# Scatter of the gated expert rows to the DRAM row table: bounds limit and accumulating write

A Trainium2 kernel in raw Bass, reviewed for correctness before it was run.

## The reference

~~~python
import numpy as np
import jax
import jax.numpy as jnp
def _softmax(x, axis=-1):
    return jax.nn.softmax(x, axis=axis)
def _gelu(x):
    return jax.nn.gelu(x, approximate=True)
def _silu(x):
    return jax.nn.silu(x)
def _sigmoid(x):
    return jax.nn.sigmoid(x)
def _layernorm(x, axis=-1, eps=1e-05):
    m = jnp.mean(x, axis=axis, keepdims=True)
    v = jnp.var(x, axis=axis, keepdims=True)
    return (x - m) / jnp.sqrt(v + eps)
def _scatter_add(tgt, idx, src, axis=0):
    return tgt.at[idx].add(src)
def _segment_sum(src, seg, n):
    return jax.ops.segment_sum(src, seg, n)
kernel_name = 'mk_vit_tower_d1_tok_img768_r4_a660a4'
def setup_inputs(seed: int=0):
    np.random.seed(seed)
    _w = jnp.asarray
    def _rec_inputs():
        import jax
        import jax.numpy as jnp
        _rk = jax.random.key(seed)
        x = -0.00016672 + 0.999947 * jax.random.normal(jax.random.fold_in(_rk, 1), (64, 3, 96, 96), jnp.float32)
        return x
    x = _rec_inputs()
    def _L0_tok_setup():
        import jax, jax.numpy as jnp
        import numpy as np
        P = 16
        EMBED_DIM = 192
        key = jax.random.key(seed)
        k1, k2 = jax.random.split(key)
        x = jax.random.normal(k1, (64, 3, 96, 96), dtype=jnp.float32)
        W = jax.random.normal(k2, (3 * P * P, EMBED_DIM), dtype=jnp.float32) * (1.0 / np.sqrt(3 * P * P))
        return {'x': x, 'W': W}
    _L0_tok_all = _L0_tok_setup()
    _L0_tok_in = {k: v for k, v in _L0_tok_all.items() if k in ('W',)}
    del _L0_tok_all
    def _L0_attn_setup():
        import jax, jax.numpy as jnp
        import numpy as np
        import math
        N_EMBED = 192
        N_HEAD = 12
        BLOCK_SIZE = 512
        B, T = (4, 512)
        key = jax.random.key(seed)
        ks = jax.random.split(key, 5)
        x = jax.random.normal(ks[0], (B, T, N_EMBED), dtype=jnp.float32)
        s = 1.0 / math.sqrt(N_EMBED)
        W_attn = jax.random.uniform(ks[1], (3 * N_EMBED, N_EMBED), minval=-s, maxval=s, dtype=jnp.float32)
        b_attn = jax.random.uniform(ks[2], (3 * N_EMBED,), minval=-s, maxval=s, dtype=jnp.float32)
        W_o = jax.random.uniform(ks[3], (N_EMBED, N_EMBED), minval=-s, maxval=s, dtype=jnp.float32)
        b_o = jax.random.uniform(ks[4], (N_EMBED,), minval=-s, maxval=s, dtype=jnp.float32)
        return {'x': x, 'W_attn': W_attn, 'b_attn': b_attn, 'W_o': W_o, 'b_o': b_o}
    _L0_attn_all = _L0_attn_setup()
    _L0_attn_in = {k: v for k, v in _L0_attn_all.items() if k in ('W_attn', 'b_attn', 'W_o', 'b_o')}
    del _L0_attn_all
    def _L0_ffn_setup():
        import jax, jax.numpy as jnp
        import numpy as np
        E, C, F, K = (8, 192, 768, 2)
        key = jax.random.key(seed)
        k0, k1, k2, k3 = jax.random.split(key, 4)
        B, T = (8, 512)
        return {'x': jax.random.normal(k0, (B, T, C), jnp.float32), 'router_w': jax.random.normal(k1, (E, C), jnp.float32) * 0.02, 'w1': jax.random.normal(k2, (E, C, F), jnp.float32) * 0.02, 'b1': jnp.zeros((E, F), jnp.float32), 'w2': jax.random.normal(k3, (E, F, C), jnp.float32) * 0.02, 'b2': jnp.zeros((E, C), jnp.float32)}
    _L0_ffn_all = _L0_ffn_setup()
    _L0_ffn_in = {k: v for k, v in _L0_ffn_all.items() if k in ('router_w', 'w1', 'b1', 'w2', 'b2')}
    del _L0_ffn_all
    return {'x': x, 'L0_tok_W': _L0_tok_in['W'], 'L0_attn_W_attn': _L0_attn_in['W_attn'], 'L0_attn_b_attn': _L0_attn_in['b_attn'], 'L0_attn_W_o': _L0_attn_in['W_o'], 'L0_attn_b_o': _L0_attn_in['b_o'], 'L0_ffn_router_w': _L0_ffn_in['router_w'], 'L0_ffn_w1': _L0_ffn_in['w1'], 'L0_ffn_b1': _L0_ffn_in['b1'], 'L0_ffn_w2': _L0_ffn_in['w2'], 'L0_ffn_b2': _L0_ffn_in['b2']}
def reference(x, L0_tok_W, L0_attn_W_attn, L0_attn_b_attn, L0_attn_W_o, L0_attn_b_o, L0_ffn_router_w, L0_ffn_w1, L0_ffn_b1, L0_ffn_w2, L0_ffn_b2):
    import jax
    import jax.numpy as jnp
    def _L0_tok_ref(x, W):
        import jax, jax.numpy as jnp
        import numpy as np
        P = 16
        EMBED_DIM = 192
        B, C, H, Wd = x.shape
        xp = x.reshape(B, C, H // P, P, Wd // P, P)
        xp = jnp.transpose(xp, (0, 2, 4, 3, 5, 1))
        xp = xp.reshape(B, H // P * (Wd // P), P * P * C)
        return jnp.einsum('bnd,de->bne', xp, W)
    def _L0_attn_ref(x, W_attn, b_attn, W_o, b_o):
        import jax, jax.numpy as jnp
        import numpy as np
        import math
        N_EMBED = 192
        N_HEAD = 12
        BLOCK_SIZE = 512
        B, T = (4, 512)
        Bsz, Tlen, C = x.shape
        hd = C // N_HEAD
        qkv = x @ W_attn.T + b_attn
        q, k, v = jnp.split(qkv, 3, axis=2)
        q = q.reshape(Bsz, Tlen, N_HEAD, hd).transpose(0, 2, 1, 3)
        k = k.reshape(Bsz, Tlen, N_HEAD, hd).transpose(0, 2, 1, 3)
        v = v.reshape(Bsz, Tlen, N_HEAD, hd).transpose(0, 2, 1, 3)
        att = jnp.einsum('bhqd,bhkd->bhqk', q, k) * (1.0 / math.sqrt(hd))
        causal = jnp.tril(jnp.ones((Tlen, Tlen), dtype=bool))
        att = jnp.where(causal[None, None], att, -jnp.inf)
        att = jax.nn.softmax(att, axis=-1)
        y = jnp.einsum('bhqk,bhkd->bhqd', att, v)
        y = y.transpose(0, 2, 1, 3).reshape(Bsz, Tlen, C)
        return y @ W_o.T + b_o
    def _L0_ffn_ref(x, router_w, w1, b1, w2, b2):
        import jax, jax.numpy as jnp
        import numpy as np
        E, C, F, K = (8, 192, 768, 2)
        B, T, Cc = x.shape
        flat = x.reshape(-1, Cc)
        logits = flat @ router_w.T
        probs = jax.nn.softmax(logits.astype(jnp.float32), axis=-1)
        top_w, top_i = jax.lax.top_k(probs, K)
        top_w = (top_w / top_w.sum(-1, keepdims=True)).astype(x.dtype)
        out = jnp.zeros_like(flat)
        for e in range(E):
            w_e = jnp.sum(top_w * (top_i == e), axis=-1)[:, None]
            h = jax.nn.gelu(flat @ w1[e] + b1[e], approximate=False)
            out = out + w_e * (h @ w2[e] + b2[e])
        return out.reshape(B, T, Cc)
    h = _L0_tok_ref(x, L0_tok_W)
    h = h + _L0_attn_ref(_layernorm(h, axis=-1), L0_attn_W_attn, L0_attn_b_attn, L0_attn_W_o, L0_attn_b_o)
    h = h + _L0_ffn_ref(_layernorm(h, axis=-1), L0_ffn_router_w, L0_ffn_w1, L0_ffn_b1, L0_ffn_w2, L0_ffn_b2)
    return h
_drawn_inputs = setup_inputs
def setup_inputs(seed=0):
    import zlib
    import numpy as np
    out = dict(_drawn_inputs(seed))
    spreads = {'L0_ffn_b1': (0.0, 0.374), 'L0_ffn_b2': (0.0, 0.1)}
    factors = {}
    for name, (base, spread) in spreads.items():
        noise = np.random.default_rng([zlib.crc32(name.encode()), seed]).standard_normal(out[name].shape)
        drawn = base * np.exp(spread * noise) if base else spread * noise
        out[name] = jnp.asarray(drawn.astype(out[name].dtype))
    for name, factor in factors.items():
        out[name] = (out[name] * factor).astype(out[name].dtype)
    return out
~~~

## The kernel before

This version passed the check below.

Parts that the change does not touch are left out, as marked.

~~~python
from contextlib import ExitStack
import numpy as np
import concourse.bass as bass
from concourse import mybir
F32 = mybir.dt.float32
F16 = mybir.dt.float16
BF16 = mybir.dt.bfloat16
U32 = mybir.dt.uint32
ALU = mybir.AluOpType
ACT = mybir.ActivationFunctionType
AX = mybir.AxisListType
B, CIN, IMG, PATCH = 64, 3, 96, 16
SIDE = IMG // PATCH
T = SIDE * SIDE
C, HEADS = 192, 12
HD = C // HEADS
E, F = 8, 768
DTOK = CIN * PATCH * PATCH
KT = DTOK // 128
TI = 3
TT = TI * T
NT = -(-B // TI)
HC = C // 2
HCP = 112
CA, CB = 128, C - 128
CX = CB + 2
HH = HEADS // 2
GH = 3
NG = HEADS // GH
KEYS = GH * T
GC = GH * HD
VD = HD + 1
VG = NG * VD
WQKV = 2 * C + GH * VG
FC = F // 128
LAST = B * T - (NT - 1) * TT
TOPK = 2
ST_ = 128
NS = TOPK * B * T // ST_ + E - 1
GAP, SECOND, ROW = C, C + 1, C + 2
SPARE = NS * ST_
EARLY = 12
FULL = -(-(EARLY * TT * TOPK - E * (ST_ - 1)) // ST_)
TILES = [(0, EARLY), (EARLY, NT)]
COUNTED = [EARLY, NT]
STEPS = [FULL, NS - FULL]
OUTSIDE = 8192.0
CODED = 2048 // TT
CODES = 2 * TOPK
S_X, S_W = 2.0 ** 8, 2.0 ** 10
S_XW = S_X * S_W
S_Q, S_V, S_P, S_G = 2.0 ** 6, 2.0 ** 8, 2.0 ** 12, 2.0 ** 6
EPS = 1e-5
PRODUCTS = [(0, 0), (0, 1), (1, 0)]
LAST_COLUMN = 2 * 127
LOW_A = C + CB
BLOCKS = (0, LOW_A, CA)
HIGH_A, LOWER_A, BOTH_B, HIGH_B_ONES = range(4)
UP_PRODUCTS = [(0, 0, HIGH_A), (0, 0, LOWER_A), (1, 0, HIGH_A), (0, 1, BOTH_B), (1, 1, HIGH_B_ONES)]
ROUTER_PRODUCTS = UP_PRODUCTS[:4] + [(1, 1, BOTH_B)]
FETCHED = 7
# ... lines 62 to 64 left out
def build(nc, xt, wtok, wqkv, wo, wr, b1, w1, w2, idf, idh, selq, causal, kmask, eid,
# ... lines 66 to 68 left out
    with ctx:
        def sb(name, shape, dt=F32):
            return ctx.enter_context(nc.sbuf_tensor(name, shape, dt))
        def sem(name):
            return ctx.enter_context(nc.semaphore(name))
        HS = sb("H", [128, NT * C])
        H = HS[0:TT, :]
        XRING, VRING, XSLOTS, WSLOTS = 4, 4, 8, 3
        XN = sb("XN", [128, XRING * 4 * TT], F16)
# ... lines 78 to 81 left out
        ST = sb("ST", [TT, 2 * NT * 6])
        MEAN, VAR, DM, LNV, HV, RS = [sb(n, [TT, 2 * NT]) for n in ("MEAN", "VAR", "DM", "LNV", "HV", "RS")]
        SCALE = sb("SCALE", [128, 1])
        EPSV = sb("EPSV", [TT, 1])
        ONE = sb("ONE", [2, 128], F16)
        IDF = sb("IDF", [128, 128])
        IDH = sb("IDH", [128, 128], F16)
        SELQ = sb("SELQ", [T, 128], BF16)
        CAUS = sb("CAUS", [T, T], BF16)
        KM = sb("KM", [HC, 2])
        EID = sb("EID", [TT, E])
        WA = [sb(f"WA{p}", [HC + 1, 2 * WQKV], F16) for p in "hl"]
        WO = [sb(f"WO{p}", [HC + 1, 2 * C], F16) for p in "hl"]
        WR = [sb(f"WR{p}", [128, 2 * E], F16) for p in "hl"]
        WSTG = sb("WSTG", [128, WSLOTS * F])
        XW = KT * TT
        REG = sb("REG", [128, NT * ROW + TOPK * NT * E + NT * E // 2 + 8 * NT + 2 * EARLY * E + FULL * (E - 1)])
        XHL = REG[:, 4 * XW:6 * XW].bitcast(F16)
        XS = [REG[:, n * XW:(n + 1) * XW] for n in range(4)]
        XS += [W1[1][:, 2 * (E * F - n * XW):2 * (E * F - (n - 1) * XW)].bitcast(F32) for n in range(XSLOTS - 4, 0, -1)]
        RB = REG[0:TT, 0:NT * ROW]
        RBH = RB.bitcast(F16)
        KROW = 2 * 2 * TT
        KBR = sb("KBR", [128, 1500])
        KB = KBR[0:HC, 0:2 * KROW]
        WT = [W2[0][:, E * W2E - (2 - p) * KT * C:E * W2E - (1 - p) * KT * C] for p in range(2)]
# ... lines 108 to 112 left out
        YO = [after(C) for _ in range(2)]
        EXPF, EXPI, LATE, FOUND, ANY, ISFIRST, UNUSED, TWICE, SOURCE, TARGET = [[None, None] for _ in range(10)]
# ... lines 115 to 120 left out
        LATE, UNUSED = after(TOPK * STEPS[1]), after(STEPS[1])
        cut[0] = 2 * KROW
        dispatch(0)
        BEFORE = after(64).bitcast(F16)[0:TT]
        ONES = after(64).bitcast(F16)[0:TT]
        IOTA = after(64).bitcast(F16)[0:TT]
        TILENO, CODE, SPAREROW, REAL = after(NS), after(TOPK * NT)[0:TT], after(NS), after(1)[0:TT]
        GATE = after(NS)
        SUMS = after(4 * 2 * E)
        CUM = [[SUMS[:, (2 * p + n) * 2 * E:(2 * p + n + 1) * 2 * E] for n in range(2)] for p in range(2)]
        LIMIT = [after(2 * E) for _ in range(2)]
        PASS = [after(2 * E), None]
        TAKEN, SHIFT = after(E), after(E)
        CNTI = [after(E).bitcast(I32) for _ in range(2)]
        DW = TI * (TT + T)
        PTR = sb("PTR", [128, 2 * NG * DW])
        PT = [PTR[0:KEYS, p * NG * DW:(p + 1) * NG * DW].bitcast(F16) for p in range(2)]
        SMALL = [(wtok, WT, 128, KT * C), (wqkv, WA, HC + 1, 2 * WQKV), (wo, WO, HC + 1, 2 * C), (wr, WR, 128, 2 * E),
# ... lines 139 to 145 left out
        G = WSTG[:, 0:2 * F]
        GP = [PTR[:, p * NG * DW:p * NG * DW + F].bitcast(F16) for p in range(2)]
        XRS = 4
        XR = [REG[:, n * ROW:(n + 1) * ROW] for n in range(XRS)]
# ... lines 150 to 154 left out
        XF = [sb(f"XF{n}", [TT, 2 * C]) for n in (1, 2)]
        XP = sb("XP", [TT, 2 * 2 * C], F16)
        QMX = sb("QM", [128, 2 * 2 * DW])
        QM = QMX[0:HC, :]
        YM = QMX[:, 0:4 * ST_].bitcast(F16)
        VP = sb("VP", [TT, VRING * GH * 2 * VG], F16)
        VB = sb("VB", [KEYS, VRING * TI * GH * 2 * VG], F16)
        LG = sb("LG", [TT, NT * E])
        MX = sb("MX", [TT, 2 * HEADS])
        PR = sb("PR", [TT, 2 * HEADS * T])
        RD = sb("RD", [TT, 2 * HEADS])
        YF = sb("YF", [TT, 2 * C])
        YP = sb("YP", [TT, 2 * 2 * C], F16)
        YT = sb("YT", [128, 2 * 4 * ST_], F16)
        XT = sb("XT", [128, 2 * 3 * TT], F16)
# ... lines 170 to 173 left out
        OH = beside(TOPK * NT * E)[0:TT]
        CHOSEN = beside(NT * E // 2).bitcast(F16)[0:TT]
        RT = beside(8 * NT)[0:TT]
        room = beside(2 * EARLY * E + FULL * (E - 1))
        SAME, REST = room[0:TT, 0:EARLY * E], room[0:TT, EARLY * E:2 * EARLY * E]
        PASSED = [room[:, 2 * EARLY * E:], room[:, 0:STEPS[1] * (E - 1)]]
        OWN = [XF[0][:, 0:TOPK * EARLY * E], WSTG[0:TT, 2 * F:2 * F + TOPK * NT * E]]
        SLOTS, BEYOND = [[XF[0][:, (TOPK + n) * EARLY * E:(TOPK + n + 1) * EARLY * E],
                          WSTG[0:TT, 2 * F + (TOPK + n) * NT * E:2 * F + (TOPK + n + 1) * NT * E]] for n in range(2)]
        SLOTF, HIGH, LOW, SLOTI, BITS = [[room[0:TT, n * TOPK * EARLY:(n + 1) * TOPK * EARLY], PR[:, n * TOPK * NT:(n + 1) * TOPK * NT]]
                                         for n in range(5)]
        SLOTI, BITS = [[ap.bitcast(U32) for ap in aps] for aps in (SLOTI, BITS)]
        LOW[1] = LOW[1][:, 0:TOPK * (NT - EARLY)]
        AT_HIGH = [XP[:, 0:TOPK * EARLY * (STEPS[0] + 1)], VB[0:TT, 0:TOPK * NT * (STEPS[1] + 1)]]
        later = (NT - EARLY) * ST_ // 2
        AT_LOW = [[XN[0:TT, 0:EARLY * ST_], VP[:, 0:EARLY * ST_]],
                  [PTR[0:TT, k * NG * DW + NG * DW // 2:k * NG * DW + NG * DW // 2 + later].bitcast(F16) for k in range(TOPK)]]
        PSA = ctx.enter_context(nc.psum_tensor("PSA", [128, 8 * 512], F32))
# ... lines 192 to 222 left out
        up_mm, gelu_done, gh_done, gl_done, down_mm, y_done = [sem(n) for n in ("up_mm", "gelu_done", "gh_done", "gl_done", "down_mm", "y_done")]
        y_stored = [sem(f"y_stored{u}") for u in range(2)]
        parts_in, summed, out_stored = [sem(f"parts_in{n}") for n in range(len(BATCHES))], sem("summed"), sem("out_stored")
        CONSTS = [(IDF, idf), (IDH, idh), (SELQ, selq), (CAUS, causal), (KM, kmask), (EID, eid)]
        LATER = [(REAL, real), (BEFORE, before), (TILENO, tileno), (IOTA, iota), (CODE, codes), (SPAREROW, spare)]
        CHOICE = [13, 14]
        GATES = [n + 4 for n in CHOICE]
        FILLS = 12
        V_IN = 16 * TI * GH
        RELOADS = 6
        READY = [(3, 6), (5, 10)]
        BY_POOL = 16
# ... lines 235 to 265 left out
        PIECES = 2 * E
        PROJ, ROUT = 208, 448
# ... lines 268 to 275 left out
        FIRST_NORM, GROUP, DRAIN = 8, 4, 3
        EMBEDDED = {11: -6, 13: -5, 15: -4, 17: -3, 19: -2, 21: -1}
# ... lines 278 to 289 left out
        NORMS = [(0, FIRST_NORM), (FIRST_NORM, NT)]
# ... lines 291 to 315 left out
        def _(sp):
# ... lines 317 to 382 left out
            for n in range(RELOADS):
                sp.wait_ge(y_done, FULL + 3 + 3 * n)
                a, b = [m * (B * T // 128 // RELOADS) * C for m in (n, n + 1)]
                sp.dma_start(HS[:, a:b], hrows[0:B * T, :].rearrange("(p j) c -> p (j c)", p=128)[:, a:b]).then_inc(h_in, 16)
            for u in range(2):
                sp.wait_ge(y_stored[u], 16 * ((NS + 1 - u) // 2))
            parts = yrows[0:TOPK * B * T, :].rearrange("(p j k) c -> p (j k c)", p=128, k=TOPK)
            for n, (at, tokens, home) in enumerate(BATCHES):
                sp.dma_start(home, parts[:, 2 * at * C:2 * (at + tokens) * C]).then_inc(parts_in[n], 16)
            for n, (at, tokens, home) in enumerate(BATCHES):
                sp.wait_ge(summed, 2 * n + 2)
                sp.dma_start(out.rearrange("(p j) c -> p (j c)", p=128)[:, at * C:(at + tokens) * C],
                             HS[:, at * C:(at + tokens) * C]).then_inc(out_stored, 16)
            sp.wait_ge(out_stored, 16 * len(BATCHES))
        @block.gpsimd
        def _(gp):
            fills = [(EPSV[:, :], EPS / S_X ** 2), (ONE[:, :], S_G), (SCALE[:, :], S_W), (XN[HC:HC + 1, :], 0.0),
                     (XN[HC:HC + 1, :].rearrange("p (t c) -> p t c", t=XRING)[:, :, 0:2 * TT], S_X),
                     (YT[HC:HC + 1, :], 0.0), (YT[HC:HC + 1, :].rearrange("p (t c) -> p t c", t=2)[:, :, 0:2 * ST_], S_X)]
            fills.append((QM[:, :], 0.0))
            fills += [(VB[:, :].bitcast(F32), 0.0), (PTR[:, :], 0.0), (ONES, 1.0), (SUMS, 0.0)]
            for n, (dst, value) in enumerate(fills):
                need(gp, consts_set, n)
                nc.gpsimd.memset(dst, value).then_inc(consts_set, 1)
            def norm1_row(t):
                need(gp, rs_done, 1 if t < FIRST_NORM else 2)
                need(gp, n1_lo, t - 1)
                nc.gpsimd.tensor_scalar(two(XF[0], t, C), htile(t), MEAN[:, t:t + 1], RS[:, t:t + 1],
                                        ALU.subtract, ALU.mult).then_inc(n1_row, 1)
            def norm1_low(t):
                need(gp, n1_hi, t + 1)
                xp = two(XP, t, 2 * C)
                nc.gpsimd.tensor_tensor(xp[:, C:2 * C], two(XF[0], t, C), xp[:, 0:C], ALU.subtract).then_inc(n1_lo, 1)
            def norm2_row(t):
                need(gp, rs_done, group(t) + 1)
                need(gp, n2_lo, 2 * t - 2)
                nc.gpsimd.tensor_scalar(two(XF[1], t, C), htile(t), MEAN[:, NT + t:NT + t + 1], RS[:, NT + t:NT + t + 1],
                                        ALU.subtract, ALU.mult).then_inc(n2_row, 1)
            def norm2_low(t):
                need(gp, n2_hi, t + 1)
                x = two(XF[1], t, C)
                nc.gpsimd.tensor_tensor(rows2(t, C, CB), x[:, CA:C], rows2(t, CA, CB), ALU.subtract).then_inc(n2_lo, 1)
                nc.gpsimd.tensor_tensor(rows2(t, LOW_A, CA), x[:, 0:CA], rows2(t, 0, CA), ALU.subtract).then_inc(n2_lo, 1)
            def y_low(t):
                need(gp, yh_done, t + 1)
                yp = two(YP, t, 2 * C)
                nc.gpsimd.tensor_tensor(yp[:, C:2 * C], two(YF, t, C), yp[:, 0:C], ALU.subtract).then_inc(yl_done, 1)
            for i in range(-6, NT):
                if has(i + 5):
                    norm1_low(i + 5)
                for t in norm2_at(i - 1):
                    norm2_low(t)
                if has(i - 1):
                    y_low(i - 1)
                if has(i + 6):
                    norm1_row(i + 6)
                for t in norm2_at(i):
                    if t < BY_POOL:
                        norm2_row(t)
            def gather_rows(s):
                p, n = part(s)
                if n == 0:
                    gp.wait_ge(rows_kept, 16 * 2)
                    gp.wait_ge(rows_stored[p], 16 * 2)
                    gp.wait_ge(table[p], READY[p][0])
                need(gp, xr_mm, s - XRS + 1)
                need(gp, gate_done, s - XRS + 1)
                gp.indirect_dma_start(out=XR[s % XRS], out_offset=None, in_=(xfull, xrows)[p],
                                      in_offset=bass.IndirectOffsetOnAxis(ap=entry(SOURCE, s), axis=0)).then_inc(rows_in[s % XRS], 16)
            def store_rows(s):
                p, n = part(s)
                if n == 0:
                    gp.wait_ge(table[p], READY[p][1])
                gp.wait_ge(y_done, s + 1)
                gp.indirect_dma_start(out=yrows, out_offset=bass.IndirectOffsetOnAxis(ap=entry(TARGET, s), axis=0),
                                      in_=YO[s % 2], in_offset=None).then_inc(y_stored[s % 2], 16)
            y_low(21)
            gp.wait_ge(s_mm, NT)
            gp.wait_ge(yl_done, NT)
            nc.gpsimd.memset(YM[CB:CX, :].rearrange("p (u c) -> p u c", u=2)[:, :, 3 * ST_:], S_X).then_inc(ones_set, 1)
            for s in range(4):
                gather_rows(s)
            for s in range(4, FETCHED):
                gather_rows(s)
            for s in range(NS):
                store_rows(s)
                if s + FETCHED < FULL:
                    gather_rows(s + FETCHED)
                elif s == FULL - 6:
                    gather_rows(FULL)
                    gather_rows(FULL + 1)
                elif s == FULL - 5:
                    gather_rows(FULL + 2)
                elif FULL - 4 <= s and s + FETCHED < NS:
                    gather_rows(s + FETCHED)
        @block.scalar
        def _(act):
            def small_hi_part(n):
                act.wait_ge(raw_in[n], 16)
                nc.scalar.activation(SMALL[n][1][0][:, :], RAW[n], ACT.Copy, scale=S_W).then_inc(small_hi, 1)
            def patch_hi(t):
                act.wait_ge(x_in[t % XSLOTS], 16 * (t // XSLOTS + 1))
                need(act, emb_mm, t - 1)
                nc.scalar.activation(xhl(t % 2, 0), XS[t % XSLOTS], ACT.Copy, scale=S_X).then_inc(xh_done, 1)
            def h_out(t):
                act.wait_ge(emb_mm, t + 1)
                nc.scalar.activation(htile(t), bank(5 + t % 2, TT, C), ACT.Copy, scale=1 / S_XW).then_inc(h_done, 1)
            def inverse_deviation(n):
                a, b = NORMS[n]
                act.wait_ge(mv_done, 9 * n + 7)
                nc.scalar.activation(LNV[:, a:b], VAR[:, a:b], ACT.Ln, bias=EPSV[:, 0:1], scale=1 / (C * S_X ** 2)).then_inc(ln_done, 1)
                act.wait_ge(ln_done, 2 * n + 1)
                nc.scalar.activation(RS[:, a:b], LNV[:, a:b], ACT.Exp, scale=-0.5).then_inc(ln_done, 1)
            def norm1_hi(t):
                need(act, n1_row, t + 1)
                need(act, n1_mm, t - 1)
                nc.scalar.activation(two(XP, t, 2 * C)[:, 0:C], two(XF[0], t, C), ACT.Copy).then_inc(n1_hi, 1)
            def norm1_out(t):
                need(act, n1_mm, t + 1)
                need(act, yt_mm, t - 4)
                need(act, qk_mm, t - XRING + 1)
                need(act, v_mm, t - XRING + 1)
                at = t % XRING * 4 * TT
                nc.scalar.activation(XN[0:HC, at:at + 4 * TT], bank(7, HC, 4 * TT, F16), ACT.Copy).then_inc(n1_done, 1)
            def norm2_hi(t):
                need(act, n2_row, min(t + 1, BY_POOL))
                need(act, n2v_row, t + 1 - BY_POOL)
                nc.scalar.activation(rows2(t, 0, C), two(XF[1], t, C), ACT.Copy).then_inc(n2_hi, 1)
            def norm2_out(t):
                need(act, n2_mm, t + 1)
                need(act, r_mm, t - 1)
                nc.scalar.activation(two(XT, t, 3 * TT), bank(7, 128, 3 * TT, F16), ACT.Copy).then_inc(n2_done, 1)
            def piece_hi(n):
                to, at, raw = piece(n)
                act.wait_ge(w_in[n % WSLOTS], 16 * (n // WSLOTS + 1))
                nc.scalar.activation(to[0][:, at:at + raw.shape[1]], raw, ACT.Copy, scale=S_W).then_inc(w_hi, 1)
            def qk_hi(t):
                need(act, qk_mm, t + 1)
                need(act, s_mm, t - 1)
                qk = bank(0, HC, 4 * TT)
                nc.scalar.activation(diag(QM, t % 2, 2), qk[:, 0:2 * TT].rearrange("p (b q) -> p b q", q=T), ACT.Copy,
                                     scale=S_Q / S_XW).then_inc(qh_done, 1)
                for odd in range(2):
                    nc.scalar.activation(keys(t, odd), qk[:, 2 * TT:4 * TT], ACT.Copy, scale=KM[:, odd:odd + 1]).then_inc(kh_done, 1)
            def v_hi(t):
                need(act, v_mm, t + 1)
                need(act, o_mm, t - VRING + 1)
                nc.scalar.activation(values(t)[:, :, 0, :], bank(1, TT, GH * VG).rearrange("p (h r) -> p h r", h=GH),
                                     ACT.Copy, scale=S_V / S_XW).then_inc(vh_done, 1)
            def exps(t):
                need(act, sub_done, t + 1)
# ... lines 534 to 635 left out
        def _(dve):
# ... lines 637 to 650 left out
            def variances(n):
# ... lines 652 to 655 left out
                mean, dm, var = MEAN[:, a:b], DM[:, a:b], VAR[:, a:b]
                nc.vector.tensor_tensor(mean, s[:, :, 1], s[:, :, 4], ALU.add).then_inc(mv_done, 1)
                nc.vector.tensor_tensor(dm, s[:, :, 1], s[:, :, 4], ALU.subtract).then_inc(mv_done, 1)
                nc.vector.tensor_tensor(var, s[:, :, 2], s[:, :, 5], ALU.add).then_inc(mv_done, 1)
                dve.wait_ge(mv_done, 9 * n + 3)
                nc.vector.tensor_scalar(mean, mean, 0.5, None, ALU.mult).then_inc(mv_done, 1)
                nc.vector.scalar_tensor_tensor(dm, dm, 0.25 * C, dm, ALU.mult, ALU.mult).then_inc(mv_done, 1)
                dve.wait_ge(mv_done, 9 * n + 5)
                nc.vector.tensor_tensor(var, var, dm, ALU.add).then_inc(mv_done, 1)
                dve.wait_ge(mv_done, 9 * n + 6)
                nc.vector.tensor_scalar(HV[:, a:b], var, -0.5 / (C * S_X ** 2), -0.5 * EPS / S_X ** 2, ALU.mult, ALU.add).then_inc(mv_done, 1)
            def refine(n):
                a, b = NORMS[n]
# ... lines 669 to 673 left out
                dve.wait_ge(mv_done, 9 * n + 9)
                nc.vector.scalar_tensor_tensor(rs, t1, 1.5, rs, ALU.add, ALU.mult).then_inc(rs_done, 1)
            def v_lo(t):
                need(dve, vh_done, t + 1)
# ... lines 678 to 699 left out
            def residual(t):
                need(dve, op_mm, t + 1)
                need(dve, o_mm, upto(t + 2))
                nc.vector.scalar_tensor_tensor(htile(t), bank(6, TT, 512)[:, PROJ:PROJ + C], 1 / S_XW, htile(t), ALU.mult, ALU.add).then_inc(h2_done, 1)
            def logits(t):
                need(dve, r_mm, t + 1)
# ... lines 706 to 713 left out
            def choose(p, k):
# ... lines 715 to 740 left out
                if k == 0:
                    nc.vector.scalar_tensor_tensor(rest, first, -1e30, logit, ALU.mult, ALU.add).then_inc(done, 1)
                else:
                    nc.vector.tensor_tensor(CHOSEN[:, a * E:b * E], first, taken, ALU.add).then_inc(done, 1)
                    if p:
                        dve.wait_ge(done, 13)
                        last = CHOSEN[:, (NT - 1) * E:NT * E]
                        nc.vector.tensor_scalar(last, last, REAL[:, 0:1], None, ALU.mult).then_inc(done, 1)
            carry = RB.rearrange("p (t c) -> p t c", c=ROW)
            def gates(p):
                a, b = TILES[p]
                ratio, gate = [RT[:, n * NT + a:n * NT + b] for n in (1, 6)]
                dve.wait_ge(gap_exp[p], 1)
                nc.vector.tensor_scalar(gate, ratio, 1.0, S_G * S_W, ALU.add, ALU.mult).then_inc(route[p], 1)
                dve.wait_ge(route[p], CHOICE[p] + 1)
                nc.vector.reciprocal(gate, gate).then_inc(route[p], 1)
# ... lines 757 to 760 left out
            def tile_counts(p):
                done = count[p]
                dve.wait_ge(rank_mm[p], 1 if p else 2)
                if p:
                    nc.vector.scalar_tensor_tensor(CNTI[p], counts_at(p), float(ST_ - 1), TAKEN, ALU.add, ALU.subtract).then_inc(done, 1)
                else:
                    nc.vector.tensor_scalar(CNTI[p], counts_at(p), 0.0, None, ALU.add).then_inc(done, 1)
                dve.wait_ge(done, 1)
                nc.vector.tensor_scalar(CNTI[p], CNTI[p], 7, None, ALU.logical_shift_right).then_inc(done, 1)
                dve.wait_ge(done, 2)
                nc.vector.tensor_copy(CUM[p][0][:, E:2 * E], CNTI[p]).then_inc(done, 1)
                for n, d in enumerate((1, 2, 4)):
                    dve.wait_ge(done, 3 + n)
                    a = CUM[p][n % 2]
                    nc.vector.tensor_tensor(CUM[p][1 - n % 2][:, E:2 * E], a[:, E:2 * E], a[:, E - d:2 * E - d], ALU.add).then_inc(done, 1)
                dve.wait_ge(done, 6)
                if p:
                    nc.vector.tensor_scalar(LIMIT[p], CUM[p][1], float(ST_), None, ALU.mult).then_inc(done, 1)
                    dve.wait_ge(done, 7)
                    nc.vector.tensor_tensor(SHIFT, LIMIT[p][:, E - 1:2 * E - 1], TAKEN, ALU.subtract).then_inc(done, 1)
# ... lines 781 to 784 left out
            def name_experts(p):
# ... lines 786 to 788 left out
                if p == 0:
                    nc.vector.tensor_scalar(PASS[p], CUM[p][1], float(FULL), None, ALU.min).then_inc(done, 1)
                    dve.wait_ge(done, 1)
                    ends = PASS[p]
# ... lines 793 to 796 left out
                dve.wait_ge(done, 2 - p)
                nc.vector.tensor_reduce(EXPF[p], passed, AX.X, ALU.add).then_inc(done, 1)
                dve.wait_ge(done, 3 - p)
                nc.vector.tensor_copy(EXPI[p], EXPF[p]).then_inc(done, 1)
            def slots(p):
# ... lines 802 to 806 left out
                if p:
                    nc.vector.tensor_tensor(by_expert(SLOTS[p]), by_expert(ranks_at(p)), SHIFT[0:TT].unsqueeze(1).to_broadcast(shape), ALU.add).then_inc(done, 1)
                    dve.wait_ge(done, 9)
                    nc.vector.tensor_tensor(by_expert(BEYOND[p]), by_expert(SLOTS[p]), starts.unsqueeze(1).to_broadcast(shape), ALU.is_lt).then_inc(done, 1)
                else:
                    nc.vector.tensor_tensor(by_expert(SLOTS[p]), by_expert(ranks_at(p)), starts.unsqueeze(1).to_broadcast(shape), ALU.add).then_inc(done, 1)
                    dve.wait_ge(done, 9)
                    nc.vector.tensor_tensor(by_expert(BEYOND[p]), by_expert(SLOTS[p]), ends.unsqueeze(1).to_broadcast(shape), ALU.is_ge).then_inc(done, 1)
                dve.wait_ge(done, 10)
                nc.vector.scalar_tensor_tensor(SLOTS[p], BEYOND[p], OUTSIDE, SLOTS[p], ALU.mult, ALU.add).then_inc(done, 1)
            def own_slots(p):
                done, tiles = count[p], COUNTED[p]
# ... lines 819 to 821 left out
                dve.wait_ge(done, 12)
                nc.vector.tensor_reduce(SLOTF[p], OWN[p].rearrange("p (n e) -> p n e", e=E), AX.X, ALU.add).then_inc(done, 1)
                dve.wait_ge(done, 13)
                nc.vector.tensor_copy(SLOTI[p], SLOTF[p]).then_inc(done, 1)
                dve.wait_ge(done, 14)
                nc.vector.tensor_scalar(BITS[p], SLOTI[p], 7, None, ALU.logical_shift_right).then_inc(done, 1)
                dve.wait_ge(done, 15)
                nc.vector.tensor_copy(HIGH[p], BITS[p]).then_inc(done, 1)
                dve.wait_ge(done, 16)
                a, b = TILES[p]
                high, slot = [ap.rearrange("p (k t) -> p k t", k=TOPK)[:, :, a:b] for ap in (HIGH[p], SLOTF[p])]
                nc.vector.scalar_tensor_tensor(LOW[p].rearrange("p (k t) -> p k t", k=TOPK), high, -float(ST_), slot, ALU.mult, ALU.add).then_inc(done, 1)
            def place_high(p):
                shape = [TT, TOPK * COUNTED[p], STEPS[p]]
# ... lines 836 to 850 left out
            def sources_full():
# ... lines 852 to 855 left out
                dve.wait_ge(done, 1)
                nc.vector.tensor_tensor(ANY[0], FOUND[0][:, 0:n], FOUND[0][:, n:2 * n], ALU.add).then_inc(done, 1)
                dve.wait_ge(done, 2)
                nc.vector.tensor_scalar(SOURCE[0], ANY[0], -1.0, 0.0, ALU.add, ALU.max).then_inc(done, 1)
                nc.vector.tensor_scalar(ISFIRST[0], FOUND[0][:, 0:n], 0.0, None, ALU.is_gt).then_inc(done, 1)
                dve.wait_ge(done, 4)
                nc.vector.scalar_tensor_tensor(TWICE[0], ANY[0], 2.0, ISFIRST[0], ALU.mult, ALU.subtract).then_inc(done, 1)
                dve.wait_ge(done, 5)
                nc.vector.tensor_scalar(TARGET[0], TWICE[0], -1.0, None, ALU.add).then_inc(done, 1)
            def sources_rest():
                done = table[1]
# ... lines 867 to 870 left out
                nc.vector.tensor_scalar(late, sums[:, :, 1, :], 0.0, float(TT * CODED), ALU.is_gt, ALU.mult).then_inc(done, 1)
                nc.vector.tensor_reduce(found, sums.rearrange("p k h s -> p k s h"), AX.X, ALU.add).then_inc(done, 1)
                dve.wait_ge(done, 2)
                nc.vector.tensor_tensor(FOUND[1], FOUND[1], LATE, ALU.add).then_inc(done, 1)
                dve.wait_ge(done, 3)
                nc.vector.tensor_tensor(ANY[1], FOUND[1][:, 0:n], FOUND[1][:, n:2 * n], ALU.add).then_inc(done, 1)
                dve.wait_ge(done, 4)
                nc.vector.tensor_scalar(SOURCE[1], ANY[1], -1.0, 0.0, ALU.add, ALU.max).then_inc(done, 1)
                nc.vector.tensor_scalar(ISFIRST[1], FOUND[1][:, 0:n], 0.0, None, ALU.is_gt).then_inc(done, 1)
                nc.vector.scalar_tensor_tensor(UNUSED, ANY[1], 0.0, SPAREROW[:, FULL:NS], ALU.is_equal, ALU.mult).then_inc(done, 1)
                dve.wait_ge(done, 6)
                nc.vector.scalar_tensor_tensor(TWICE[1], ANY[1], 2.0, ISFIRST[1], ALU.mult, ALU.subtract).then_inc(done, 1)
                dve.wait_ge(done, 8)
                nc.vector.tensor_tensor(TWICE[1], TWICE[1], UNUSED, ALU.add).then_inc(done, 1)
                dve.wait_ge(done, 9)
                nc.vector.tensor_scalar(TARGET[1], TWICE[1], -1.0, None, ALU.add).then_inc(done, 1)
            def row2(t):
                dve.wait_ge(rs_done, group(t) + 1)
# ... lines 889 to 950 left out
            def rows_out(s):
# ... lines 952 to 959 left out
                nc.vector.scalar_tensor_tensor(GATE[:, s:s + 1], entry(ISFIRST, s), x[:, GAP:GAP + 1], x[:, SECOND:SECOND + 1],
                                               ALU.mult, ALU.add).then_inc(gate_done, 1)
            def hidden_lo(s):
                dve.wait_ge(gh_done, s + 1)
                g = slice(s % 2 * F, (s % 2 + 1) * F)
                low(GP[1][:, g], G[:, g], S_G, GP[0][:, g]).then_inc(gl_done, 1)
            def gated(s):
                dve.wait_ge(down_mm, s + 1)
                dve.wait_ge(gate_done, s + 1)
                need(dve, y_stored[s % 2], 16 * (s // 2))
                nc.vector.tensor_scalar(YO[s % 2], bank(4, ST_, C), GATE[:, s:s + 1], None, ALU.mult).then_inc(y_done, 1)
            stats(NT - 1)
            variances(1)
# ... lines 973 to 1048 left out
            for n, (at, tokens, home) in enumerate(BATCHES):
# ... lines 1050 to 1052 left out
                for k in range(TOPK):
                    if k:
                        dve.wait_ge(summed, 2 * n + 1)
                    nc.vector.tensor_tensor(h, h, part[:, :, k, :], ALU.add).then_inc(summed, 1)
        @block.tensor
        def _(pe):
# ... lines 1059 to 1107 left out
            def scores(t):
# ... lines 1109 to 1111 left out
                for r in range(3):
                    nc.tensor.matmul(bank(2 + r, 128, 4 * T), SELQ[:, :], CAUS[:, :].unsqueeze(1).to_broadcast([T, 4, T]), start=True, stop=False)
                for c in range(2):
                    for b in range(TI):
                        at = (2 * (t % 2) + c) * DW + b * TT
                        for r in range(3):
                            ins = nc.tensor.matmul(bank(2 + r, 128, 4 * T)[:, c * 2 * T:(c + 1) * 2 * T], QM[r * 32:(r + 1) * 32, at:at + 128],
                                                   key_pairs(t, c, b, r), start=False, stop=(c, b) == (1, TI - 1))
                ins.then_inc(s_mm, 1)
            def transpose_probs(t):
# ... lines 1122 to 1215 left out
            def ranks(p):
# ... lines 1217 to 1226 left out
                ins.then_inc(rank_mm[p], 1)
                nc.tensor.matmul(ranks_at(p), BEFORE[:, 0:TT], CHOSEN[:, 0:tiles * E], start=True, stop=False)
                for d in range(1, tiles):
                    ins = nc.tensor.matmul(ranks_at(p)[:, d * E:], ONES[:, 0:TT], CHOSEN[:, 0:(tiles - d) * E], start=False, stop=d == tiles - 1)
                ins.then_inc(rank_mm[p], 1)
            def tables(p):
# ... lines 1233 to 1271 left out
            def up(s, u, e, below):
                pe.wait_ge(xt_done, 2 * s + 2)
                need(pe, gelu_done, s - 1)
                for f in range(FC):
                    w = f % (FC // 2) * ST_
                    weights = w1_at(e, f)
                    for k, (a, c, n) in enumerate(UP_PRODUCTS):
                        at = (u * 4 + n) * ST_
                        rows = CX if n == HIGH_B_ONES else 128
                        ins = nc.tensor.matmul(bank(2 * u + f // (FC // 2), 128, FC // 2 * ST_)[:, w:w + ST_],
                                               weights[a, c], YM[0:rows, at:at + ST_], start=k == 0, stop=k == len(UP_PRODUCTS) - 1)
                    if below is not None:
                        down_addresses(below, f)
                if below is not None:
                    down_addresses(below, FC)
                ins.then_inc(up_mm, 1)
            def down(s, u, e, ahead):
                pe.wait_ge(gl_done, s + 1)
                need(pe, y_done, s)
                for f in range(FC):
                    weights = w2_at(e, f)
                    for a, b in PRODUCTS:
                        at = (u * FC + f) * ST_
                        nc.tensor.matmul(bank(4, ST_, C), GP[a][:, at:at + ST_], weights[b],
                                         start=(f, a, b) == (0, 0, 0), stop=False)
                    if ahead is not None:
                        up_addresses(ahead, f)
                ins = nc.tensor.matmul(bank(4, ST_, C), ONE[:, :], w2_at(e, FC)[0], start=False, stop=True)
                ins.then_inc(down_mm, 1)
            def experts(p, s, n):
# ... lines 1302 to 1349 left out
            pe.wait_ge(table[0], 1)
            up(0, 0, expert[0], None)
            for f in range(FC):
                up_addresses(expert[1], f)
            norm2_transpose(24, 20)
            transpose_rows(2)
            up(1, 1, expert[1], None)
            for f in range(FC):
                up_addresses(expert[2], f)
# ... lines 1359 to 1361 left out
            for s in range(NS):
# ... lines 1363 to 1375 left out
                elif s == 6:
                    tables(1)
                down(s, u, expert[s], expert[s + 3] if s + 3 < NS else None)
def kernel(**inputs):
    import ml_dtypes
# ... lines 1381 to 1408 left out
    data = {
# ... lines 1410 to 1418 left out
        "idh": np.eye(128, dtype=np.float16),
        "selq": np.pad(np.arange(T)[:, None] == tok[None, :] % T, ((0, 0), (0, 128 - TT))).astype(ml_dtypes.bfloat16),
        "causal": np.where(np.arange(T)[:, None] >= np.arange(T)[None, :], 0.0, -1e30).astype(ml_dtypes.bfloat16),
        "kmask": np.where(np.arange(HC)[:, None] // HD % 2 == np.arange(2), S_Q / S_XW, 0.0).astype(np.float32),
        "before": (tok[:, None] < np.arange(128)[None, :]).astype(np.float16),
        "tileno": np.tile(np.arange(NS), (ST_, 1)).astype(np.float32),
        "iota": np.tile(np.arange(128), (TT, 1)).astype(np.float16),
        "codes": np.tile(TT * (np.arange(NT) % CODED), TOPK)[None, :].repeat(TT, 0).astype(np.float32) + tok[:, None].astype(np.float32) + 1,
        "spare": (np.arange(NS)[None, :] * ST_ + np.arange(ST_)[:, None] + TOPK * NT * TT + 1).astype(np.float32),
        "real": (tok[:, None] < LAST).astype(np.float32),
        "eid": np.tile(E - np.arange(E), (TT, 1)).astype(np.float32),
    }
    nc = bacc.Bacc("TRN2", target_bir_lowering=False, num_devices=1)
    arrays, args = {}, []
    for name in ("eid", "before", "tileno", "iota", "codes", "spare", "real"):
        data[name] = data.pop(name)
    for name, a in data.items():
        arrays[name] = np.ascontiguousarray(a)
        args.append(nc.dram_tensor(name, a.shape, mybir.dt.from_np(a.dtype), kind="ExternalInput").ap())
    args.append(nc.dram_tensor("hrows", (NT * TT, C), F32, kind="Internal").ap())
    args.append(nc.dram_tensor("xfull", (EARLY * TT, ROW), F32, kind="Internal").ap())
    args.append(nc.dram_tensor("xrows", (NT * TT, ROW), F32, kind="Internal").ap())
    args.append(nc.dram_tensor("yrows", (TOPK * NT * TT + SPARE, C), F32, kind="Internal").ap())
    args.append(nc.dram_tensor("out", (B * T, C), F32, kind="ExternalOutput").ap())
# ... lines 1443 to 1446 left out
~~~

## The change

The gpsimd scatter that sends each step's gated expert output to `yrows` now carries a bounds limit of `TOPK * NT * TT - 1`. Padding slots, whose targets lie in the spare rows, are dropped instead of written. The scatter also uses the DMA's inline adder, so a row is summed into its destination rather than copied over it. Targets, semaphores and the final two-way sum on the Vector engine stay as they were.

~~~diff
--- before.py
+++ after.py
@@ -454,9 +454,9 @@
                 if n == 0:
                     gp.wait_ge(table[p], READY[p][1])
                 gp.wait_ge(y_done, s + 1)
                 gp.indirect_dma_start(out=yrows, out_offset=bass.IndirectOffsetOnAxis(ap=entry(TARGET, s), axis=0),
-                                      in_=YO[s % 2], in_offset=None).then_inc(y_stored[s % 2], 16)
+                                      in_=YO[s % 2], in_offset=None, bounds_check=TOPK * NT * TT - 1, oob_is_err=False, compute_op=ALU.add).then_inc(y_stored[s % 2], 16)
             y_low(21)
             gp.wait_ge(s_mm, NT)
             gp.wait_ge(yl_done, NT)
             nc.gpsimd.memset(YM[CB:CX, :].rearrange("p (u c) -> p u c", u=2)[:, :, 3 * ST_:], S_X).then_inc(ones_set, 1)
~~~

## The check

The check is the build for the chip, then a run in the instruction-level simulator with its race detector on. The run must end, and the outputs must be finite and agree with the reference within bounds. The ways it can end:

A. it passes
B. a data race: two accesses to the same memory (SBUF, PSUM or DRAM) that nothing orders, a PSUM bank conflict among them
C. a semaphore race: a wait that different increments can meet, or an increment or clear that is not ordered with a wait and can change what the wait sees
D. deadlock or hang: instructions wait on each other for ever, whether the build finds the cycle, the simulator stops, or the run times out
E. NaN or inf turns up in an output or on the way
F. wrong values: finite, but they differ from the reference by more than the check allows
G. a read of memory that was never written or still holds another tile's data, or an access out of bounds
H. the build refuses the kernel: no space, an operand or instruction that the hardware rules do not allow, or a check of the builder such as low-precision accumulation
I. the chip stops the program with an error

## The review, before the run

**Sizes.** B=64, T=36, TT=108 and NT=22. `TOPK*NT*TT` = 4752, `TOPK*B*T` = 4608 and NS = 36+7 = 43. FULL = ceil((2592-1016)/128) = 13, so STEPS = [13, 30]. `yrows` has 4752 + 5504 = 10256 rows.

**Bounds limit.**
- A used slot has ANY = token+1. `TWICE = 2*ANY - ISFIRST` and `TARGET = TWICE - 1` give row 2t for the first choice and 2t+1 for the second. These are rows 0..4607, all at or under the limit 4751.
- An unused slot has ANY = 0 and gets `SPAREROW - 1` = 4752 + 128s + p with s >= 13, so at least 6416. It is over the limit and dropped, and `oob_is_err=False` keeps that from being an error.
- Only the second part can have unused slots. The first part holds 13 tiles that are guaranteed full.
- The final load reads only `yrows[0:TOPK * B * T, :]`, so no dropped row is needed. Safe.

**Semaphores.**
- The increments are unchanged at 16 per store, alternating over `y_stored[s % 2]`: 22 stores on 0 and 21 on 1.
- SP waits `16 * ((NS + 1 - u) // 2)` = 352 and 336. These match, provided dropped rows still let the DMA complete.
- `gated` waits `need(dve, y_stored[s % 2], 16 * (s // 2))` before reusing `YO[s % 2]`, and the store waits `y_done` s+1. Safe.

**Ordering between stores.** Stores s and s+1 may be in flight together, and accumulation turns each write into a read and a write. Each (token, choice) pair has one target, so the rows are disjoint both within a DMA and between DMAs. No addition can be lost to a duplicate index. The earlier version had the same overlap of plain scatters and passed. A detector that takes an accumulating DMA as touching the whole tensor could still object. That is a smaller risk.

**Legality.** The DMA is issued from gpsimd, where the Trainium skill's page "DMA: Bandwidth & Descriptors" places accumulating DMAs. It also describes accumulate-add for indirect scatters with unique indices. Both sides are fp32, so there is no cast. A builder refusal of this argument combination is possible but not indicated.

**What the adder adds to.** This is the place that deserves the least trust.
- The scatter used to define `yrows` by overwriting. With `compute_op=ALU.add` the result is old row + `YO`, so every destination row must hold zero before the first store.
- `yrows` is declared `nc.dram_tensor("yrows", (TOPK * NT * TT + SPARE, C), F32, kind="Internal")`, so no input fills it.
- The gpsimd `fills` list sets EPSV, ONE, SCALE, XN, YT, QM, VB, PTR, ONES and SUMS. All are SBUF, and none is DRAM.
- The change adds no zeroing DMA and no wait for one. The old kernel had no reason to clear a table in which it overwrote every row it read, so the omitted lines are unlikely to do it.
- Each row 0..4607 receives exactly one store, so no plain write to it comes first.

In the simulator never-written memory is NaN. NaN + y is NaN in every used row. SP then loads `parts` into each batch's `home`, and `nc.vector.tensor_tensor(h, h, part[:, :, k, :], ALU.add)` carries the NaN into HS and `out`. All 2304 output rows are affected. On a chip the sum would instead include whatever the DRAM held. The same defect could be reported as a read of unwritten memory, but NaN fill makes NaN the likelier first sign.

**Other paths.** Gathers from `xfull` and `xrows`, the gates, PSUM bank 4 and the weights are untouched.

Chances: A 8, B 10, C 1, D 2, E 52, F 4, G 14, H 8, I 1.

Forecast: E.

## The result

The version produced NaN or inf.

~~~text
NonfiniteError: yrows has 245760 nan elements, 100%
~~~

## Why

The fault is the argument `compute_op=ALU.add` on the scatter in `store_rows`. Before the change the scatter copied `YO[s % 2]` over the addressed rows of `yrows`, so the old contents did not matter. With the add, each addressed row becomes its old contents plus the `YO` row. The scatter now reads its own destination.

Nothing shown gives that destination a first value. `yrows` is declared with `kind="Internal"`, so no input fills it. The gpsimd `fills` list and the other memsets shown target on-chip tensors only, and the diff adds no write to `yrows`. The earlier version had no need of one. The targets of used slots are 2t for the first choice and 2t+1 for the second. Each row from 0 to 4607 is therefore hit once, and that one hit is now an addition, never a plain write.

The order of events is as follows. The simulator fills unwritten memory with NaN. Each accumulating store adds a finite row to a NaN row, which leaves NaN. SP waits for both `y_stored` semaphores and then loads `parts[:, 2 * at * C:2 * (at + tokens) * C]` from `yrows`.

The count in the message fits that load. A batch of `tokens` tokens per partition moves 128 · 2 · 192 · tokens = 49152 · tokens elements, and 245760 / 49152 = 5. The whole of `yrows` is 10256 · 192 = 1969152 elements, and one store moves 128 · 192 = 24576, so neither matches. The text most likely reports a final load of five tokens per partition, every element of it NaN. `BATCHES` is among the lines left out, so this is an inference from the arithmetic.

No repair is shown. The smallest one is to remove `compute_op=ALU.add` and keep the bounds limit (not run). It should cure the fault, because the store would again define each row that the final load reads. The version without both new pieces passed the check, so the plain scatter is known to work.

A larger repair would keep the add, write zeros to rows 0 to 4607 of `yrows` first, and make the first store wait for that write (not run). It gains nothing, since each row receives exactly one addend.

The arguments `bounds_check=TOPK * NT * TT - 1` and `oob_is_err=False` do not account for the NaN by the arithmetic of the targets. Used slots go to rows up to 4607, under the limit of 4751. Unused slots go to row 6416 or later, and the final load never reads those.

The evidence does not settle whether the bounded scatter without the add would pass the whole check. The message would also look the same if the limit had wrongly dropped every row, because the rows would then still be unwritten. Nothing in the code points that way.

## On a chip

Yes, probably as wrong values rather than a certain NaN: the Trainium skill's page "DMA: Bandwidth & Descriptors" says an accumulating DMA reads its destination, so each row would be added to whatever DRAM held there. That nothing clears `yrows` rests on the code shown, and what the DRAM would hold is not shown.

## The review in hindsight

The forecast was right. The deciding step was "every destination row must hold zero before the first store", followed by a check of the `yrows` declaration, the `fills` list and the diff for any write that could supply the zeros. The note that each row receives exactly one store closed the other way out, since no plain write precedes the addition.

The statement that the omitted lines were "unlikely to do it" was an inference, and a sound one: the kernel before overwrote every row it read. The review followed the NaN through the Vector additions to `out`; the tool's report came earlier on that path, at `yrows`. It also left the choice between NaN and an unwritten read to likelihood, which was fair: the NaN fill and the add settle the content of the rows, but not which report the tool makes.

## What to carry to other kernels

When a store changes from a copy to an accumulate, its destination becomes an input. Find the write that gives every destination row its first value and the wait that puts it before the first accumulate; an internal DRAM tensor that used to be fully overwritten usually has neither. If each row receives only one addend and nothing is meant to lie under it, the add gains nothing over the plain copy.
